# A change to a kernel

A Trainium2 kernel in raw Bass. Each change is traced through the code before it is run; then its result is given, and at the end why.

## The inputs

From the reference program:

~~~python
kernel_name = 'mk_decoder_postln_d1_seqx_r4_cb35d7'
~~~

The reference program's inputs, by name, type and shape:

~~~text
x: float32 [4, 1024, 256]
ctx_1024: float32 [4, 64, 256]
L0_attn_W_in: float32 [512, 256]
L0_attn_conv_w: float32 [256, 1, 5]
L0_attn_conv_b: float32 [256]
L0_attn_a_param: float32 [256]
L0_attn_W_out: float32 [256, 256]
L0_attn_ln_w: float32 [256]
L0_attn_ln_b: float32 [256]
L0_xattn_Wq: float32 [256, 256]
L0_xattn_Wk: float32 [256, 256]
L0_xattn_Wv: float32 [256, 256]
L0_xattn_gru_wih: float32 [768, 256]
L0_xattn_gru_whh: float32 [768, 256]
L0_xattn_gru_bih: float32 [768]
L0_xattn_gru_bhh: float32 [768]
L0_xattn_slot_norm_w: float32 [256]
L0_xattn_input_norm_w: float32 [256]
L0_ffn_gate_w: float32 [8, 256]
L0_ffn_expert_w: float32 [8, 256, 256]
~~~

## The kernel

This version passes the check below. Parts that the changes do not touch are left out, as marked.

~~~python
from contextlib import ExitStack
import concourse.bass as bass
from concourse import mybir
ALU = mybir.AluOpType
ACT = mybir.ActivationFunctionType
F32 = mybir.dt.float32
F32R = mybir.dt.float32r
I32 = mybir.dt.int32
AX_X = mybir.AxisListType.X
P = 128
BANK = 512
EPS_LN = 1e-5
EPS_RMS = 1e-6
EPS_ATTN = 1e-6
B = 4
ITERS = 3
RSQRT_SEED = 0x5F3759DF
PASSES = ((0, 0), (1, 0), (0, 1))
def decoder_layer(nc, x, xT, ctxT, vecs, w_inT, w_outT, wq, wkT, wvT, wihT, whhT, gateT, expertT,
                  lnw, lnb, ident_in, order_in, out, x1_dram):
    TOK, D = x.shape
    M = ctxT.shape[1] // B
    T = TOK // B
    C = D // P
    J = T // BANK
    TJ = BANK // P
    NT = T // P
    G3 = wihT.shape[1]
    E = gateT.shape[1]
# ... lines 30 to 34 left out
    U = J * C
    SCALE = float(D) ** -0.5
    ROW = D + 2
    REGION = P + TOK
# ... lines 39 to 41 left out
    TG = 3
# ... lines 43 to 45 left out
    assert C == 2 and J == 2 and TJ == 4 and 2 * M == P and vecs.shape[2] == NV
# ... lines 47 to 50 left out
    rows = nc.dram_tensor("sorted_rows", (E * REGION + P, ROW), F32, kind="Internal").ap()
    ew_dram = nc.dram_tensor("expert_plus", (D, E * D), F32, kind="Internal").ap()
    pads = rows[0:E * REGION].rearrange("(e r) d -> r e d", e=E)[0:P]
# ... lines 54 to 58 left out
    with root:
        def space(stack, side=None):
            def sb(name, shape, dt=F32):
                return stack.enter_context(nc.sbuf_tensor(name, shape, dt, side=side))
            return sb
        def sem(name):
            return root.enter_context(nc.semaphore(name))
        sb = space(root)
        psum = root.enter_context(nc.psum_tensor("psum", [P, 8, BANK], F32))
        alias = ExitStack()
        sba = space(alias)
        early_hi = sba("early_hi", [P, C * B * T])
        early_lo = sba("early_lo", [P, C * B * T + 2 * C * HALO])
        alias.close()
        slots = [sb("slots_hi", [P, C, B, T], F32R), sb("slots_lo", [P, C, B, T], F32R)]
        sb("slots_end", [P, 2 * C * HALO])
        full = sb("slots_full", [P, C, B, T])
# ... lines 76 to 85 left out
        s_hi, s_lo, sq_done, ssum_done = sem("s_hi"), sem("s_lo"), sem("sq_done"), sem("ssum_done")
# ... lines 87 to 117 left out
        x1_T, x1_ev, x1_hi, x1_lo = sem("x1_T"), sem("x1_ev"), sem("x1_hi"), sem("x1_lo")
# ... lines 119 to 121 left out
        ctx_sq, ctx_ms, ctx_act, ctx_n = sem("ctx_sq"), sem("ctx_ms"), sem("ctx_act"), sem("ctx_n")
        kv_scaled, neg_set = sem("kv_scaled"), sem("neg_set")
        k_mm, k_ev, v_mm, v_ev = sem("k_mm"), sem("k_ev"), sem("v_mm"), sem("v_ev")
        fold_mm, fold_ev = sem("fold_mm"), sem("fold_ev")
        vp_mm, vp_hi, vp_sub, vp_lo = sem("vp_mm"), sem("vp_hi"), sem("vp_sub"), sem("vp_lo")
        wh_hi, wh_lo = sem("wh_hi"), sem("wh_lo")
        bias_set = sem("bias_set")
        score_mm, topped, exped, inverted = sem("score_mm"), sem("topped"), sem("exped"), sem("inverted")
        stack_hi, stack_lo, d_mm, d_ln, d_rd = sem("stack_hi"), sem("stack_lo"), sem("d_mm"), sem("d_ln"), sem("d_rd")
        attn_done, at_hi, at_lo = sem("attn_done"), sem("at_hi"), sem("at_lo")
# ... lines 132 to 137 stand in the diff
        x1_in3 = [sem(f"x1_in3_{r}") for r in range(2)]
        e_half, s_half = sem("e_half"), sem("s_half")
        w_add, w_mid, d_dve, ew_in = sem("w_add"), sem("w_mid"), sem("d_dve"), sem("ew_in")
        corner_set, plus_out = sem("corner_set"), sem("plus_out")
        tile_mm, score_ev, row_ev, sq_ev = sem("tile_mm"), sem("score_ev"), sem("row_ev"), sem("sq_ev")
        route, rank_mm, dest_step, send_set = (
            sem("route"), sem("rank_mm"), sem("dest_step"), sem("send_set"))
        row_out = [sem(f"row_out_{g}") for g in range(5)]
        tab, base_set, more_set = sem("tab"), sem("base_set"), sem("more_set")
        gat_in = [sem(f"gat_in_{r}") for r in range(4)]
# ... lines 148 to 165 left out
        sbo("before_sums", [P, 2, T])
        stack_f = sbo("stack_f", [P, T])
# ... lines 168 to 170 left out
        inv = sb4("inv", [P, T])
        sc = sb4("sc", [P, T])
        stack = [sb4(f"stack{i}", [P, T], F32R) for i in range(2)]
# ... lines 174 to 177 left out
        at = [sb4(f"at{i}", [P, T], F32R) for i in range(3)]
# ... lines 179 to 192 left out
        Z_B, XN_B, S_B = 2, 5, 6
        TURNS = (0, 4, 1)
        PAIRS = ITERS * 2
        QU = 2 * U
        NB = 2 * J
        LAST = PAIRS - 1
        UL = QU * LAST
# ... lines 200 to 209 left out
        NSOON = 5 * TG
        NE = NSOON // TG
        NLAST = NTL - NSOON
# ... lines 213 to 234 left out
        def part(p):
            if p < NG - 1:
                return p % 2, slice(0, TG)
            return (NG - 1) % 2, slice(0, TG - 1) if p == NG - 1 else slice(TG - 1, TG)
# ... lines 239 to 242 left out
        def r_bank(u):
            return TURNS[2 * u % 3]
        def hn_bank(u):
            return TURNS[(2 * u + 1) % 3]
# ... lines 247 to 252 left out
        def blk(j):
            return slice(j * BANK, (j + 1) * BANK)
        def seq(k, h):
            return 2 * (k % 2) + h
        def place(q):
            return q // U, (q // C) % J, q % C
        def block_of(i):
            return i // J, blk(i % J)
# ... lines 261 to 272 left out
        gates = sb1("gates", [P, 2, C, T])
# ... lines 274 to 288 left out
        oidx = sbg("out_index", [P, 4, TG], I32)
        a_cnt, a_full, a_ends, a_first, a_from, a_rise = (
            sbg(f"soon_{name}", [P, E]) for name in ("cnt", "full", "ends", "first", "from", "rise"))
        a_passed = sbg("soon_passed", [P, NSOON, E])
        a_exp, a_row = sbg("soon_exp", [P, NSOON]), sbg("soon_row", [P, NSOON])
        a_base, a_off = sbg("soon_base", [P, NSOON], I32), sbg("soon_off", [P, NSOON], I32)
        ring.close()
        p2 = ExitStack()
        sb2 = space(p2, "right")
# ... lines 298 to 304 stand in the diff
            return v_ih[b // 2][:, b % 2, w, :]
        HG = G3 // 2
        BM = B * M
        CT = C * T
        H_AT, L_AT = 2 * CT, 2 * CT
        def matrix(flat, at_col, n):
            return flat[:, at_col:at_col + C * n].rearrange("p (c n) -> p c n", c=C)
        def by_tokens(v):
            return v.rearrange("p j (t d) -> p j t d", d=D)
        xF = [matrix(early_hi, CT, T), matrix(early_hi, H_AT + CT, T)]
        cvs = [matrix(early_lo, CT, T), full[:, :, B - 1, :]]
        val = matrix(early_lo, L_AT + CT, T + 2 * HALO)
# ... lines 317 to 326 left out
        GB, VB, OB = 0, 2, 4
        TBS = (6, 7, 0, 1)
        TAPS = K - 1
        H2 = NT // 2
        WINDOWS = ((0, 1, 1, 0), (0, 2, 2, 1), (1, 2, 0, 2), (0, 1, 3, 0), (1, 2, 0, 3), (0, 1, 4, 0), (1, 2, 0, 4))
        FIRST = (0, 1, 3, 5)
        SECOND = (1, 2, 4, 6)
        def turn_bank(i):
            return TBS[i % 4] if i < 2 * H2 else TBS[i % 2]
        def value_bank(i):
            return TBS[i % 2] if i < B else VB + i % 2
        def half(h):
            return slice(h * M, (h + 1) * M)
        def cols_of(j):
            return slice(j * BANK, (j + 1) * BANK)
        def tiles(j):
            return slice(j * TJ, (j + 1) * TJ)
        with nc.Block(no_gpsimd_drain=True) as block:
            @block.sync
            def _(sp):
# ... lines 347 to 359 left out
                def save(b):
                    for j in range(J):
                        sp.wait_ge(x1_ev, H2 * b + H2 // J * (j + 1))
# ... lines 363 to 386 left out
                sp.dma_start(rows[E * REGION:E * REGION + P], pad).then_inc(pad_saved, 16)
# ... lines 388 to 391 left out
                    save(b)
                def load_x1(i):
                    b, cols = block_of(i)
                    if 2 <= i < 6:
                        sp.wait_ge(w_add, i - 1)
                    if i >= 6:
                        sp.wait_ge(w_mid, i - 5)
                    sp.dma_start(x1b[:, i % 2], x1_f[:, :, b, cols]).then_inc(x1_in3[i % 2], 16)
                sp.wait_ge(rc_set, 8)
# ... lines 401 to 411 stand in the diff
                    sp.wait_ge(x1_saved[i], 16 * NB)
                for i in range(NB + 2):
                    load_x1(i)
                sp.wait_ge(tile_mm, 2 * NT)
                sp.wait_ge(plus_out, 16 * (C + 1))
                sp.dma_start(ew, chunks(ew_dram)).then_inc(ew_in, 16)
                for i in range(NB + 2, 2 * NB):
                    load_x1(i)
                def row_of(i):
                    at = a_base[0:1, i:i + 1] if i < NSOON else t_base[0:1, i - NSOON:i - NSOON + 1]
                    return sp.value_load(at)
                def gather(i, at_row, signal):
                    sp.dma_start(gat[:, i % (4 * TG), :], rows[bass.ds(at_row, P), :]).then_inc(signal, 16)
# ... lines 425 to 446 left out
            def _(act):
                def values(b, c):
# ... lines 449 to 458 left out
                    act.activation(cvs[b % 2][:, c, :], val[:, c, 0:T], ACT.Identity, bias=col(c, V_CB),
# ... lines 460 to 466 left out
                def window(w):
                    lo, hi, n1, n2 = WINDOWS[w]
# ... lines 469 to 474 left out
                    act.activation(rss[:, lo:hi], mvs[:, lo:hi, :, 1], ACT.Ln, bias=epsc[:, 2:3]).then_inc(ln_act, 1)
                    act.wait_ge(ln_act, 2 * w + 1)
                    act.activation(rss[:, lo:hi], rss[:, lo:hi], ACT.Exp, scale=-0.5).then_inc(ln_act, 1)
                def first_rows(b, lo=0, hi=NT):
                    act.wait_ge(off1, b + 1)
                    for t in range(lo, hi):
                        act.activation(res[:, b % 2, t, :], res[:, b % 2, t, :], ACT.Identity,
                                       bias=nms[:, 0, t:t + 1], scale=rss[:, 0, t:t + 1]).then_inc(n1_done, 1)
                def second_rows(b, lo=0, hi=NT):
                    act.wait_ge(off2, b + 1)
                    for t in range(lo, hi):
# ... lines 486 to 507 left out
                def keys_values():
# ... lines 509 to 511 left out
                    for c in range(C):
                        act.wait_ge(v_mm, c + 1)
                        twice = psum[:, OB + c, 0:BM].rearrange("p (b h m) -> p b h m", b=B, h=1).broadcast_to(
                            [P, B, 2, M])
# ... lines 516 to 521 left out
                def value_high(i):
                    b, h = i // 2, i % 2
                    act.wait_ge(vp_mm, i + 1)
                    act.activation(vp(0, b)[:, h * HG:(h + 1) * HG], psum[:, value_bank(i), 0:HG],
                                   ACT.Copy).then_inc(vp_hi, 1)
                def value_low(i):
                    b, h = i // 2, i % 2
                    act.wait_ge(vp_sub, i + 1)
                    act.activation(vp(1, b)[:, h * HG:(h + 1) * HG], psum[:, value_bank(i), 0:HG],
                                   ACT.Copy).then_inc(vp_lo, 1)
                def new_slots(b, lo=0, hi=H2):
                    if b == B - 1:
                        act.wait_ge(add_done, NT * B)
                    for q in range(lo, hi):
# ... lines 536 to 540 left out
                        act.activation(slots[0][:, :, b, tok_cols], turned, ACT.Copy).then_inc(x1_hi, 1)
# ... lines 542 to 549 left out
                def spread_roots(f, bank):
# ... lines 551 to 553 left out
                    act.activation(pair_banks(inv), psum[:, bank:bank + J, :], ACT.Copy).then_inc(rstd_done, 1)
# ... lines 555 to 618 left out
                def rms(f):
                    act.wait_ge(ss_mm, NB * (f - 1))
# ... lines 621 to 639 left out
                def r_gate(k, q):
                    c, u = q % C, QU * k + q
                    act.wait_ge(r_mm, u + 1)
                    if u > 2:
                        act.wait_ge(s_dve, u - 2)
                    act.activation(X(u), psum[:, r_bank(u), :], ACT.Sigmoid,
                                   bias=brz[:, c, 0:1]).then_inc(r_act, 1)
                def n_gate(k, q):
                    c, u = q % C, QU * k + q
                    act.wait_ge(t2_dve, u + 1)
                    act.activation(X(u), X(u), ACT.Tanh, bias=col(c, V_BIH + 2)).then_inc(n_act, 1)
                def z_gate(k, q):
                    c, u = q % C, QU * k + q
                    act.wait_ge(z_mm, u + 1)
                    if u > 2:
                        act.wait_ge(s_dve, u - 2)
                    act.activation(Z(u), psum[:, Z_B + u % 2, :], ACT.Sigmoid,
                                   bias=brz[:, c, 1:2]).then_inc(z_act, 1)
                def squares(k, m):
                    h, j = m // J, m % J
                    act.wait_ge(s_dve, QU * k + C * (m + 1))
                    act.wait_ge(ssum_done, NB * k + m)
                    act.activation(sqb[:], full[:, :, seq(k, h), blk(j)], ACT.Square).then_inc(sq_done, 1)
# ... lines 663 to 740 left out
                for k in range(1, LAST):
# ... lines 742 to 775 left out
                    if not later:
                        act.wait_ge(d_mm, PAIRS)
                        act.wait_ge(at_lo, 2 * PAIRS)
# ... lines 779 to 834 left out
            def _(pool):
                def add_bias(b):
                    for q in range(H2):
                        j, a = 2 * q // TJ, 2 * q % TJ
                        part = xts[b][:, j, a:a + 2, :]
                        pool.wait_ge(res_done, H2 * b + q + 1)
# ... lines 841 to 854 left out
                pool.memset(val[:, :, HALO + T:], 0.0).then_inc(consts_set, 1)
# ... lines 856 to 871 left out
                def difference(k, q):
# ... lines 873 to 879 left out
                    pool.tensor_tensor(DF(u), full[:, c, seq(k, h), blk(j)], X(u), ALU.subtract).then_inc(d_pool, 1)
                def add_squares(k, m):
                    n = NB * k + m
                    if m == 2:
                        pool.wait_ge(at_lo, 2 * k + 3)
                    pool.wait_ge(sq_done, n + 1)
                    if k > 0:
                        pool.wait_ge(ss_mm, NB * k)
                    pool.tensor_tensor(ssb[:, m, :], sqb[:, 0, :], sqb[:, 1, :], ALU.add).then_inc(ssum_done, 1)
                def low(k, m, c):
                    h, j = m // J, m % J
                    b = seq(k, h)
                    pool.wait_ge(s_hi, NB * k + m + 1)
                    last = pool.tensor_tensor(slots[1][:, c, b, blk(j)], full[:, c, b, blk(j)],
                                              slots[0][:, c, b, blk(j)].bitcast(F32), ALU.subtract)
                    if c == C - 1:
                        last.then_inc(s_lo, 1)
                def add_x1(i):
                    b, cols = block_of(i)
                    pool.wait_ge(x1_in3[i % 2], 16 * (i // 2 + 1))
                    pool.wait_ge(s_dve, UL - QU + C * (i + 1))
# ... lines 901 to 987 left out
            def _(pe):
                def project(b, lo=0, hi=C):
                    pe.wait_ge(x_in[b % 2], 16 * (b // 2 + 1))
                    for c in range(lo, hi):
                        n = C * b + c
                        for bank, done, free, at_col in ((VB, val_mm, val_ev, D + c * P), (GB, gate_mm, gate_ev, c * P)):
                            if n == 0 and bank == GB:
                                pe.wait_ge(g1_in, 16)
                            for j in range(J):
# ... lines 997 to 1000 left out
                                for k in range(C):
                                    last = pe.matmul(psum[:, bank + j, :], wi[:, k, at_col:at_col + P],
                                                     xF[b % 2][:, k, cols_of(j)], start=k == 0, stop=k == C - 1)
                                last.then_inc(done, 1)
                def output(b, lo=0, hi=NT):
# ... lines 1006 to 1008 left out
                    for t in range(lo, hi):
                        q = t // 2
                        if t % 2 == 0 and H2 * b + q > 1:
                            pe.wait_ge(res_done, H2 * b + q - 1)
                        if b == 1 and t == 0:
                            pe.wait_ge(v_ev, C)
                        for k in range(C):
                            last = pe.matmul(psum[:, OB + q % 2, (t % 2) * D:(t % 2 + 1) * D],
                                             gates[:, b % 2, k, t * P:(t + 1) * P], wo[:, k, :],
                                             start=k == 0, stop=k == C - 1)
                        last.then_inc(out_mm, 1)
                def transposes(b, lo=0, hi=NT):
# ... lines 1021 to 1024 left out
                    for t in range(lo, hi):
# ... lines 1026 to 1033 left out
                        for c in range(C):
                            at_col = c * D + (t % 2) * P
                            last = pe.matmul(psum[:, turn_bank(i), at_col:at_col + P],
                                             res[:, b % 2, t, c * P:(c + 1) * P], ident[:], is_transpose=True,
                                             start=t % 2 == 0 and c == 0, stop=b > 1, skip_group_check=True)
                        last.then_inc(x1_T, 1)
                def low_parts(b):
                    for q in range(H2):
                        i = H2 * b + q
                        pe.wait_ge(x1_hi, i + 1)
                        pe.matmul(psum[:, turn_bank(i), :].rearrange("p (c n) -> p c n", c=C), neg[:],
                                  slots[0][:, :, b, 2 * q * P:2 * (q + 1) * P], start=False, stop=True,
                                  skip_group_check=True).then_inc(x1_rest, 1)
                def context_square():
                    pe.wait_ge(ctx_sq, 1)
                    for c in range(C):
                        last = pe.matmul(psum[:, TBS[1], 0:BM], mean_f[:], kT[:, c, :], start=c == 0, stop=c == C - 1)
                    last.then_inc(ctx_ms, 1)
                def keys_and_values():
                    pe.wait_ge(ctx_n, C)
                    pe.wait_ge(kv_scaled, 2 * C)
                    pe.wait_ge(res_done, H2)
                    for banks, w, done in ((TBS, wk_r, k_mm), ((OB, OB + 1), wv_r, v_mm)):
                        for c in range(C):
                            for k in range(C):
                                last = pe.matmul(psum[:, banks[c], 0:BM], w[:, k, c * P:(c + 1) * P], cx[:, k, :],
                                                 start=k == 0, stop=k == C - 1)
                            last.then_inc(done, 1)
                def folded():
                    pe.wait_ge(k_ev, C)
                    pe.wait_ge(wq_in, 16)
                    for c in range(C):
                        for k in range(C):
                            last = pe.matmul(psum[:, TBS[c], 0:BM], wq_r[:, k, c * P:(c + 1) * P], kT[:, k, :],
                                             start=k == 0, stop=k == C - 1)
                        last.then_inc(fold_mm, 1)
                def value_input(i):
# ... lines 1071 to 1080 left out
                    for k in range(C):
                        last = pe.matmul(psum[:, value_bank(i), 0:HG], v_sb[:, k, b].rearrange("p h m -> p (h m)"),
                                         wih_r[:, k, h * HG:(h + 1) * HG], start=k == 0, stop=k == C - 1)
                    last.then_inc(vp_mm, 1)
                def value_rest(i):
                    b, h = i // 2, i % 2
                    pe.wait_ge(vp_hi, i + 1)
                    pe.matmul(psum[:, value_bank(i), 0:HG], neg[:], vp(0, b)[:, h * HG:(h + 1) * HG],
                              start=False, stop=True, skip_group_check=True).then_inc(vp_sub, 1)
                def spread(f, bank):
                    pe.wait_ge(rr_act, 4 * f + 4)
                    if f == 0:
                        pe.wait_ge(res_done, H2 * (B - 1))
                    else:
                        pe.wait_ge(x1_hi, H2 * B)
                    for t in range(NT):
                        for h in range(2):
                            root = rrs[:, 2 * f + h, t:t + 1].broadcast_to([P, M])
                            last = pe.matmul(psum[half(h), bank + t // TJ, t % TJ * P:(t % TJ + 1) * P], root, ident[:],
                                             start=True, stop=True)
                    last.then_inc(rr_mm, 1)
                def half_scores(f, bank):
                    for j in range(J):
                        for c in range(C):
                            for h in range(2):
                                b = seq(f, h)
                                last = pe.matmul(psum[half(h), bank + j, :], fold[:, c, b, :],
                                                 full[:, c, b, cols_of(j)], start=c == 0, stop=c == C - 1)
                        last.then_inc(score_mm, 1)
                def first_scores(f, bank):
                    pe.wait_ge(fold_ev, C)
                    pe.wait_ge(x1_ev, 2 * H2 * (f + 1))
                    pe.wait_ge(rstd_done, f + 1)
                    if f == 0:
                        pe.wait_ge(x1_low, H2 + 2)
                    half_scores(f, bank)
                def first_sums():
                    pe.wait_ge(stack_lo, 1)
                    for j in range(J):
                        for h in range(2):
                            mine = half(h)
                            last = pe.matmul(psum[mine, S_B + j, :], ones_h[mine, mine].bitcast(F32),
                                             stack_f[mine, cols_of(j)], start=True, stop=True)
                    last.then_inc(d_mm, 1)
                def first_hidden(q, gate, bank):
                    if gate == 0:
                        pe.wait_ge(x1_low, 2 * H2 - 1 + q)
# ... lines 1128 to 1131 left out
                    pairs = [(wh[w][:, i, gate * D + c * P:gate * D + (c + 1) * P], slots[d][:, i, seq(0, h), blk(j)])
# ... lines 1133 to 1179 left out
                def mean_squares(f):
                    pe.wait_ge(ssum_done, NB * (f - 1))
                    pe.wait_ge(d_ln, f)
                    for j in range(J):
                        for h in range(2):
                            pe.matmul(psum[half(h), S_B + j, :], mean_f[:, 0:M], ssb[:, J * h + j, :],
                                      start=True, stop=True).then_inc(ss_mm, 1)
                def scores(f):
                    pe.wait_ge(s_dve, QU * (f - 1))
                    pe.wait_ge(ss_ln, f - 1)
                    half_scores(f, S_B)
                def sums(f):
                    pe.wait_ge(stack_lo, f + 1)
                    for j in range(J):
                        for d in range(2):
                            last = pe.matmul(psum[:, S_B + j, :], ones_h[:], stack[d][:, blk(j)],
                                             start=d == 0, stop=d == 1)
                    last.then_inc(d_mm, 1)
                def gate_mean():
                    pe.wait_ge(gw_in, 16 * (C + 1))
                    pe.wait_ge(d_ln, PAIRS)
                    for c in range(C):
                        last = pe.matmul(psum[:, S_B, 0:E], mean_f[:], eyeg[:, c, P:P + E], start=c == 0, stop=c == C - 1)
                    last.then_inc(g_mean, 1)
                def token_bank(n):
# ... lines 1205 to 1211 left out
                    if n == 30:
                        pe.wait_ge(r_act, UL + QU)
                    if n == 31:
                        pe.wait_ge(t2_dve, UL + QU)
                def token_part(n, c):
                    return psum[:, BANK_OF[n], c * CW:(c + 1) * CW]
                def token_cols(n, w):
                    return slice((n % w) * P, (n % w + 1) * P)
                def token_tile(n):
# ... lines 1221 to 1229 left out
                    for c in range(C):
                        last = pe.matmul(token_part(n, c), full[:, c, b, token_cols(n, NT)], eyeg[:, c, :],
                                         start=True, stop=True)
                    last.then_inc(tile_mm, 1)
                def late_input(n):
# ... lines 1235 to 1237 left out
                    for c in range(C):
                        pe.matmul(token_part(n, c), x1b[:, i % 2, c, token_cols(n, TJ)], eyeg[:, c, :],
                                  start=c == 0, stop=False, skip_group_check=True)
                def late_slots(n):
                    b, i = n // NT, n // TJ
                    for c in range(C):
                        if c == 0:
                            pe.wait_ge(s_dve, UL + QU - 1)
                        elif n % TJ < TJ // 2:
                            pe.wait_ge(s_half, 1)
                        else:
                            pe.wait_ge(s_dve, UL + QU)
                        last = pe.matmul(token_part(n, c), full[:, c, b, token_cols(n, NT)], eyeg[:, c, :],
                                         start=False, stop=True, skip_group_check=True)
                    last.then_inc(tile_mm, 1)
                def ranks(g):
                    n = GROUPS[g][1]
                    pe.wait_ge(route, 7 * (g + 1))
                    if RANK_AFTER[g] is None:
                        pe.wait_ge(t_dve, UL + QU - 1)
# ... lines 1258 to 1266 left out
                def unit(k, q, between=None):
                    h, j, c = place(q)
                    b, u = seq(k, h), QU * k + q
                    between = between or {}
                    begun, late = u < 2, u == QU
                    def hidden(gate):
                        return [(wh[w][:, i, gate * D + c * P:gate * D + (c + 1) * P], slots[d][:, i, b, blk(j)])
                                for i in range(C) for w, d in PASSES]
                    def update(gate):
                        return [(vp(w, b)[:, gate * D + c * P:gate * D + (c + 1) * P],
                                 at[(2 * k + h) % 3][:, blk(j)]) for w in range(2)]
                    def run(bank, pairs, start=True, stop=True):
                        for i, (w, d) in enumerate(pairs):
                            last = pe.matmul(psum[:, bank, :], w, d, start=start and i == 0,
                                             stop=stop and i == len(pairs) - 1, skip_group_check=begun or late)
                        return last
                    if u > 1:
                        pe.wait_ge(t_dve, u - 1)
                    if u == QU:
                        pe.wait_ge(x1_lo, H2)
                    if u == QU + U:
                        pe.wait_ge(x1_lo, 2 * H2)
                    if q == 0 and k > 1:
                        pe.wait_ge(s_hi, NB * (k - 1))
                        pe.wait_ge(s_lo, NB * (k - 1))
                    if not begun:
                        run(r_bank(u), hidden(0), stop=False)
                    if late:
                        pe.wait_ge(r_act, u)
                        run(hn_bank(u), hidden(2)).then_inc(hn_mm, 1)
                        pe.wait_ge(z_act, u - 1)
                        run(Z_B + u % 2, hidden(1), stop=False)
                    if q % U == 0:
                        pe.wait_ge(at_lo, 2 * k + h + 1)
                    run(r_bank(u), update(0), start=False).then_inc(r_mm, 1)
                    if "R" in between:
                        between["R"]()
                    if not late:
                        if u > 0:
                            pe.wait_ge(r_act, u)
                        else:
                            pe.wait_ge(res_done, H2 * B)
                        run(hn_bank(u), hidden(2)).then_inc(hn_mm, 1)
                    if "HN" in between:
                        between["HN"]()
                    if u > 0:
                        pe.wait_ge(t2_dve, u)
                    run(XN_B, update(2)).then_inc(xn_mm, 1)
                    if "XN" in between:
                        between["XN"]()
                    if u > 1:
                        pe.wait_ge(z_act, u - 1)
                    if not begun and not late:
                        run(Z_B + u % 2, hidden(1), stop=False)
# ... lines 1321 to 1326 stand in the diff
                        pe.wait_ge(gat_first[t], 16)
                    elif t == 0:
                        pe.wait_ge(gat_in[g % 4], 16 * TG * len([o for o in range(g % 4, g + 1, 4) if o != NE]))
                    if i == 0:
                        pe.wait_ge(t_dve, UL + QU)
                    elif i < NSOON:
                        pe.wait_ge(turn_ev, i)
                    else:
                        pe.wait_ge(base_set, 2)
                        pe.wait_ge(turn_ev, i - 1)
                    for c in range(C):
                        last = pe.transpose(turned(i)[:, c * P:(c + 1) * P],
                                            gat[:, i % (4 * TG), c * P:(c + 1) * P], ident[:])
                    last.then_inc(turn_mm, 1)
                def offset_of(i):
# ... lines 1342 to 1345 left out
                    at = a_off[0:1, i:i + 1] if i < NSOON else t_off[0:1, i - NSOON:i - NSOON + 1]
                    return pe.value_load(at)
                def expert(i, off):
                    pe.wait_ge(turn_ev, i + 1)
                    if i == 0:
                        pe.wait_ge(ew_in, 16)
                        pe.wait_ge(z_act, UL + QU - 1)
                    if i == 1:
                        pe.wait_ge(z_act, UL + QU)
# ... lines 1355 to 1362 left out
                    for c in range(C):
                        last = pe.matmul(expert_out(i), wT[:, i % TG, c, :], ew[:, c, bass.ds(off, D)],
                                         start=c == 0, stop=c == C - 1)
                    last.then_inc(y_mm, 1)
                unit(0, 0)
                unit(0, 1, {"R": lambda: transposes(2, TJ, NT)})
                unit(0, 2, {"XN": lambda: transposes(B - 1, 0, TJ)})
                unit(0, 3, {"XN": lambda: transposes(B - 1, TJ, NT)})
                unit(0, 4, {"R": lambda: spread(1, S_B)})
                first_scores(1, S_B)
# ... lines 1373 to 1389 stand in the diff
                            token_tile(n)
                    return run_tiles
                def ranks_then(g, n):
                    def both():
                        ranks(g)
                        token_tile(n)
                    return both
                gate_mean()
                unit(LAST - 1, 7, {"XN": tiles_after(0, 1)})
                token_tile(2)
                unit(LAST, 0, {"R": tiles_after(3), "HN": tiles_after(4), "XN": tiles_after(5)})
                token_tile(6)
                unit(LAST, 1, {"R": tiles_after(7), "HN": tiles_after(8), "XN": tiles_after(9)})
                token_tile(10)
                unit(LAST, 2, {"R": ranks_then(0, 11), "HN": tiles_after(12), "XN": tiles_after(13)})
                token_tile(14)
                unit(LAST, 3, {"R": tiles_after(15), "HN": tiles_after(16), "XN": tiles_after(17)})
                token_tile(18)
                unit(LAST, 4, {"R": ranks_then(1, 19), "XN": tiles_after(20)})
                token_tile(21)
                token_tile(22)
                unit(LAST, 5, {"R": tiles_after(23), "ZH": lambda: ranks(2)})
                unit(LAST, 6, {"XN": tiles_after(24)})
                token_tile(25)
                unit(LAST, 7, {"R": tiles_after(26), "HN": tiles_after(27)})
# ... lines 1415 to 1435 left out
            def _(dve):
                def tap_step(b, c, i):
# ... lines 1438 to 1441 left out
                    dve.scalar_tensor_tensor(out=cvs[b % 2][:, c, :], in0=val[:, c, i + 1:i + 1 + T],
# ... lines 1443 to 1447 left out
                def scan(b, c):
# ... lines 1449 to 1457 left out
                    dve.tensor_tensor_scan(out=gates[:, b % 2, c, :], data0=acol[:, c:c + 1].broadcast_to([P, T]),
                                           data1=cvs[b % 2][:, c, :], initial=0.0, op0=ALU.mult,
                                           op1=ALU.add).then_inc(scanned, 1)
                def residual_part(b, q):
# ... lines 1462 to 1469 left out
                    dve.wait_ge(res_done, H2 * b + q + 1)
                    for t in (2 * q, 2 * q + 1):
                        dve.bn_stats(st6[:, t, :], res[:, b % 2, t, :]).then_inc(bn1, 1)
                    if q == H2 - 1:
# ... lines 1474 to 1476 left out
                def residual(b):
                    for q in range(H2):
                        residual_part(b, q)
                def offsets(w):
                    lo, hi, n1, n2 = WINDOWS[w]
# ... lines 1482 to 1492 left out
                def lows(b, lo=0, hi=H2):
                    for q in range(lo, hi):
                        i = H2 * b + q
                        tok_cols = slice(2 * q * P, 2 * (q + 1) * P)
                        dve.wait_ge(x1_hi, i + 1)
                        dve.tensor_tensor(slots[1][:, :, b, tok_cols], full[:, :, b, tok_cols],
                                          slots[0][:, :, b, tok_cols].bitcast(F32), ALU.subtract).then_inc(x1_lo, 1)
                def second(b, lo=0, hi=J):
                    for j in range(lo, hi):
# ... lines 1502 to 1506 left out
                        dve.wait_ge(xb_done, H2 * b + H2 // J * (j + 1))
# ... lines 1508 to 1511 left out
                    if hi == J:
# ... lines 1513 to 1515 left out
                def hidden_parts():
                    dve.wait_ge(w2_in, 16)
                    dve.tensor_copy(wh[0][:], whh_r).then_inc(wh_hi, 1)
                    dve.wait_ge(wh_hi, 1)
                    dve.tensor_tensor(wh[1][:], whh_r, wh[0][:].bitcast(F32), ALU.subtract).then_inc(wh_lo, 1)
# ... lines 1521 to 1542 left out
                def first_attention(h):
                    mine, other = half(h), half(1 - h)
                    dve.tensor_copy(at[h][mine, :], sc[mine, :]).then_inc(at_hi, 1)
                    dve.wait_ge(at_hi, h + 1)
                    dve.tensor_tensor(at[h][other, :], sc[mine, :], at[h][mine, :].bitcast(F32),
                                      ALU.subtract).then_inc(at_lo, 1)
# ... lines 1549 to 1597 left out
                def tops(f):
                    dve.wait_ge(rstd_done, f + 1)
                    dve.wait_ge(at_lo, 2 * f)
# ... lines 1601 to 1620 left out
                def spread_attention(f, h):
                    n = 2 * f + h
                    a = at[n % 3]
                    mine, other = half(h), half(1 - h)
                    if n > 2:
                        dve.wait_ge(z_mm, U * (n - 2))
                    dve.tensor_copy(a[mine, :], sc[mine, :]).then_inc(at_hi, 1)
                    dve.wait_ge(at_hi, n + 1)
                    dve.tensor_tensor(a[other, :], sc[mine, :], a[mine, :].bitcast(F32),
                                      ALU.subtract).then_inc(at_lo, 1)
                def hidden_part(k, q):
                    c, u = q % C, QU * k + q
                    dve.wait_ge(r_act, u + 1)
                    dve.wait_ge(hn_mm, u + 1)
                    dve.scalar_tensor_tensor(out=X(u), in0=psum[:, hn_bank(u), :], scalar=col(c, V_BHH + 2), in1=X(u),
                                             op0=ALU.add, op1=ALU.mult).then_inc(t_dve, 1)
                def input_part(k, q):
                    u = QU * k + q
                    dve.wait_ge(t_dve, u + 1)
                    dve.wait_ge(xn_mm, u + 1)
                    dve.tensor_tensor(X(u), psum[:, XN_B, :], X(u), ALU.add).then_inc(t2_dve, 1)
                def candidate(k, q):
                    hidden_part(k, q)
                    input_part(k, q)
                def mix(k, q, between=None):
                    h, j, c = place(q)
                    u = QU * k + q
                    if k == LAST and q > 2:
                        dve.wait_ge(n_act, u + 1)
                        dve.tensor_tensor(DF(u), full[:, c, seq(k, h), blk(j)], X(u), ALU.subtract).then_inc(d_dve, 1)
# ... lines 1651 to 1655 left out
                    dve.wait_ge(z_act, u + 1)
                    if q == 0 and k < 2:
                        dve.wait_ge(x1_saved[k], 16 * NB)
                    dve.tensor_tensor(Z(u), Z(u), DF(u), ALU.mult).then_inc(e_dve, 1)
                    dve.wait_ge(e_dve, u + 1)
                    dve.tensor_tensor(full[:, c, seq(k, h), blk(j)], X(u), Z(u), ALU.add).then_inc(s_dve, 1)
                def mix_last(between):
# ... lines 1663 to 1670 left out
                    dve.wait_ge(z_act, u + 1)
                    first, second = slice(0, BANK // 2), slice(BANK // 2, BANK)
                    dve.tensor_tensor(Z(u)[:, first], Z(u)[:, first], DF(u)[:, first], ALU.mult).then_inc(e_half, 1)
                    dve.wait_ge(e_half, 1)
                    dve.tensor_tensor(state[:, first], X(u)[:, first], Z(u)[:, first], ALU.add).then_inc(s_half, 1)
# ... lines 1676 to 1678 left out
                def high(k, m):
                    h, j = m // J, m % J
                    dve.wait_ge(s_dve, QU * k + C * (m + 1))
                    dve.tensor_copy(slots[0][:, :, seq(k, h), blk(j)],
                                    full[:, :, seq(k, h), blk(j)]).then_inc(s_hi, 1)
# ... lines 1684 to 1741 left out
                def add_block(i):
                    b, cols = block_of(i)
                    dve.wait_ge(x1_in3[i % 2], 16 * (i // 2 + 1))
                    dve.wait_ge(s_dve, UL - QU + C * (i + 1))
# ... lines 1746 to 1802 left out
                def last_climbs(link):
                    both = [P, 2, NLAST, E]
                    link(dve.tensor_tensor(
                        climbs, passed.rearrange("p (a i) e -> p a i e", a=1).broadcast_to(both),
                        rises.rearrange("p a (i e) -> p a i e", i=1).broadcast_to(both), ALU.mult))
# ... lines 1808 to 1858 left out
                candidate(0, 0)
                second(3, 1, 2)
                offsets(6)
                candidate(0, 1)
                settle(0, 0)
                first_attention(1)
                candidate(0, 2)
                settle(0, 1)
                lows(2, 0, H2 // 2)
                candidate(0, 3)
                settle(0, 2)
                lows(2, H2 // 2, H2)
                candidate(0, 4)
                settle(0, 3)
                tops(1)
                candidate(0, 5)
                weights(1)
                settle(0, 4)
                candidate(0, 6)
                settle(0, 5)
                attention(1)
                spread_attention(1, 0)
                candidate(0, 7)
                settle(0, 6)
                for k in range(1, LAST):
                    later = k + 2 < PAIRS
                    candidate(k, 0)
                    settle(k - 1, QU - 1)
                    if k == 1:
                        lows(B - 1, 0, H2 // 2)
                    candidate(k, 1)
# ... lines 1890 to 1900 stand in the diff
                    settle(k, 3)
                    candidate(k, 5)
                    settle(k, 4)
                    candidate(k, 6)
                    settle(k, 5)
                    attention(k + 1)
                    if not later:
                        gate_centre()
                    spread_attention(k + 1, 0)
                    candidate(k, 7)
                    if not later:
                        spread_attention(LAST, 1)
# ... lines 1913 to 1916 left out
                settle(LAST - 1, QU - 1)
# ... lines 1918 to 2055 left out
def kernel(x, ctx_1024, L0_attn_W_in, L0_attn_conv_w, L0_attn_conv_b, L0_attn_a_param, L0_attn_W_out, L0_attn_ln_w,
# ... lines 2057 to 2065 left out
    rows = x_.reshape(-1, d)
# ... lines 2067 to 2095 left out
~~~

## The check

Each version is built for the chip and then run in the instruction-level simulator with its race detector on. The run must end, and the outputs must be finite and agree with the reference within bounds. A version can fail by a data race, a semaphore race, a deadlock, NaN or inf, wrong values, a read of memory that it has not written, or a refusal by the build. The simulator fills memory that was never written with NaN and refuses most reads of bytes that still belong to an earlier tile.

## Change 1, to the kernel above

~~~diff
--- before.py
+++ after.py
@@ -132,6 +132,8 @@
         r_mm, hn_mm, xn_mm, z_mm = sem("r_mm"), sem("hn_mm"), sem("xn_mm"), sem("z_mm")
         r_act, z_act, n_act, t_dve, t2_dve = sem("r_act"), sem("z_act"), sem("n_act"), sem("t_dve"), sem("t2_dve")
         d_pool, e_dve, s_dve = sem("d_pool"), sem("e_dve"), sem("s_dve")
+        low_rows = sem("low_rows")
+        at_copied = [sem(f"at_copied_{h}") for h in range(2)]
         ss_mm, ss_ln, rstd_done = sem("ss_mm"), sem("ss_ln"), sem("rstd_done")
         rc_set, gw_in, g_mean, g_set = (
             sem("rc_set"), sem("gw_in"), sem("g_mean"), sem("g_set"))
@@ -298,7 +300,8 @@
         wh = [sb2(f"w_hh{i}", [P, C, G3], F32R) for i in range(2)]
         fold = sb2("fold", [P, C, B, M])
         neg = sb2("neg", [P, P], F32R)
-        sb2("value_place", [P, 3 * C * B * M - P])
+        at_x = sb2("at_copy", [P, T], F32R)
+        sb2("value_place", [P, 3 * C * B * M - P - T])
         v_ih = [sb2(f"v_ih_pair{i}", [P, 2, 2, G3], F32R) for i in range(2)]
         brz = sb2("brz", [P, C, 2])
         def vp(w, b):
@@ -401,11 +404,25 @@
                 for c in range(C):
                     sp.dma_start(corner[:, c], corners(expertT, c), allow_slow_non_contiguous=True).then_inc(gw_in, 16)
                 sp.dma_start(eyeg[:, :, P:P + E], chunks(gateT)).then_inc(gw_in, 16)
+                def copy_attention(k, h):
+                    n = 2 * k + h
+                    sp.wait_ge(at_hi, n + 1)
+                    if k > 1:
+                        sp.wait_ge(z_mm, U * (n - 1))
+                    sp.dma_start(at_x[half(1 - h), :].bitcast(F32),
+                                 at[n % 3][half(h), :].bitcast(F32)).then_inc(at_copied[h], 16)
+                copy_attention(1, 0)
                 sp.dma_start(ew_dram, expertT).then_inc(plus_out, 16)
                 sp.wait_ge(plus_out, 16)
+                copy_attention(1, 1)
+                copy_attention(2, 0)
                 sp.wait_ge(corner_set, 1)
                 for c in range(C):
                     sp.dma_start(corners(ew_dram, c), corner[:, c], allow_slow_non_contiguous=True).then_inc(plus_out, 16)
+                copy_attention(2, 1)
+                for k in range(3, LAST):
+                    for h in range(2):
+                        copy_attention(k, h)
                 sp.wait_ge(ss_mm, NB * (PAIRS - 2))
                 sp.wait_ge(ssum_done, NB * (PAIRS - 2))
                 for i in range(2):
@@ -1321,6 +1338,131 @@
                     if "ZH" in between:
                         between["ZH"]()
                     run(Z_B + u % 2, update(1), start=False).then_inc(z_mm, 1)
+                def both(lows, highs):
+                    low = high = None
+                    for i in range(max(len(lows), len(highs))):
+                        if i < len(lows):
+                            bank, w, d, start = lows[i]
+                            low = pe.matmul(psum[:, bank, :], w, d, start=start, stop=False, skip_group_check=True)
+                        if i < len(highs):
+                            bank, w, d, start = highs[i]
+                            high = pe.matmul(psum[:, bank, :], w, d, start=start, stop=True, skip_group_check=True)
+                    return low, high
+                def split_unit(k, q, before, between=None, last=False):
+                    h, j, c = place(q)
+                    b, u = seq(k, h), QU * k + q
+                    n_split = u - QU
+                    between = between or {}
+                    r, hn, z, a = r_bank(u), hn_bank(u), Z_B + u % 2, at[(2 * k + h) % 3]
+                    lo, hi = half(0), half(1)
+                    x_before, z_before = before
+                    def cols(gate):
+                        return slice(gate * D + c * P, gate * D + (c + 1) * P)
+                    def hidden(bank, gate, rows):
+                        return [(bank, wh[w][rows, i, cols(gate)], slots[d][rows, i, b, blk(j)],
+                                 rows == lo and (i, w, d) == (0, 0, 0)) for i in range(C) for w, d in PASSES]
+                    def update(bank, gate, rows, with_low):
+                        first = [(bank, vp(0, b)[rows, cols(gate)], a[rows, blk(j)], rows == lo and gate == 2)]
+                        high_part = a if rows == half(h) else at_x
+                        return first + [(bank, vp(1, b)[rows, cols(gate)], high_part[rows, blk(j)], False)][0:with_low]
+                    r_hid, hn_lo = hidden(r, 0, lo), hidden(hn, 2, lo)
+                    r_hi, hn_hi = hidden(r, 0, hi) + update(r, 0, hi, 0), hidden(hn, 2, hi)
+                    nz = len(z_before)
+                    swapped = q == 0
+                    if u == QU + U:
+                        pe.wait_ge(x1_lo, 2 * H2)
+                    if q == 0:
+                        pe.wait_ge(s_hi, NB * (k - 1))
+                        pe.wait_ge(s_lo, NB * (k - 1))
+                    if swapped:
+                        pe.wait_ge(r_act, u)
+                        one, two = hn_lo, r_hid
+                    else:
+                        pe.wait_ge(t_dve, u - 1)
+                        one, two = r_hid, hn_lo
+                    if x_before:
+                        pe.wait_ge(low_rows, 4 * n_split - 5)
+                    low, high = both(one[0:2], x_before)
+                    if x_before:
+                        high.then_inc(xn_mm, 1)
+                        pe.wait_ge(low_rows, 4 * n_split - 4)
+                    low, high = both(one[2:], z_before[0:4])
+                    if swapped:
+                        low.then_inc(low_rows, 1)
+                        pe.wait_ge(t_dve, u - 1)
+                        low, high = both(two[0:nz - 4], z_before[4:])
+                        two = two[nz - 4:]
+                        high.then_inc(z_mm, 1)
+                    if q % U == 0:
+                        pe.wait_ge(at_lo, 2 * k + h + 1)
+                    if q % U == 0 or u == QU + 1:
+                        pe.wait_ge(at_copied[h], 16 * k)
+                    if not swapped:
+                        low, high = both(update(r, 0, lo, 1), z_before[4:6])
+                        low.then_inc(low_rows, 1)
+                        pe.wait_ge(r_act, u)
+                        low, high = both(two[0:max(nz - 6, 1)], z_before[6:])
+                        two = two[max(nz - 6, 1):]
+                        if z_before:
+                            high.then_inc(z_mm, 1)
+                    if "R" in between:
+                        between["R"]()
+                    if swapped:
+                        pe.wait_ge(low_rows, 4 * n_split - 3)
+                        two = two + update(r, 0, lo, 1)
+                        highs, rest = hn_hi + r_hi, ()
+                        n = len(two)
+                        low, high = both(two, hn_hi[0:n])
+                        low.then_inc(low_rows, 1)
+                        highs = hn_hi[n:]
+                    else:
+                        pe.wait_ge(low_rows, 4 * n_split - 3)
+                        n = len(two)
+                        low, high = both(two, r_hi[0:n])
+                        low.then_inc(low_rows, 1)
+                        highs = r_hi[n:]
+                    if last:
+                        low, high = both([], highs)
+                        high.then_inc(r_mm, 1)
+                        pe.wait_ge(low_rows, 4 * n_split - 2)
+                        low, high = both([], hn_hi)
+                        high.then_inc(hn_mm, 1)
+                        pe.wait_ge(t2_dve, u)
+                        for w in range(2):
+                            mm = pe.matmul(psum[:, XN_B, :], vp(w, b)[:, cols(2)], a[:, blk(j)], start=w == 0,
+                                           stop=w == 1, skip_group_check=True)
+                        mm.then_inc(xn_mm, 1)
+                        pe.wait_ge(z_act, u - 1)
+                        pairs = [(wh[w][:, i, cols(1)], slots[d][:, i, b, blk(j)]) for i in range(C) for w, d in PASSES]
+                        pairs = pairs + [(vp(w, b)[:, cols(1)], a[:, blk(j)]) for w in range(2)]
+                        for i, (w, d) in enumerate(pairs):
+                            mm = pe.matmul(psum[:, z, :], w, d, start=i == 0, stop=i == len(pairs) - 1,
+                                           skip_group_check=True)
+                        mm.then_inc(z_mm, 1)
+                        return [], []
+                    pe.wait_ge(t2_dve, u)
+                    low, high = both(update(XN_B, 2, lo, 0), highs[0:1])
+                    low.then_inc(low_rows, 1)
+                    highs = highs[1:]
+                    if "XN" in between:
+                        between["XN"]()
+                    pe.wait_ge(z_act, u - 1)
+                    z_lo = hidden(z, 1, lo) + update(z, 1, lo, u % 2)
+                    n = len(highs)
+                    low, high = both(z_lo[0:n], highs)
+                    if swapped:
+                        if n:
+                            high.then_inc(hn_mm, 1)
+                        pe.wait_ge(low_rows, 4 * n_split - 2)
+                        low, high = both(z_lo[n:], r_hi)
+                        high.then_inc(r_mm, 1)
+                    else:
+                        high.then_inc(r_mm, 1)
+                        pe.wait_ge(low_rows, 4 * n_split - 2)
+                        low, high = both(z_lo[n:], hn_hi)
+                        high.then_inc(hn_mm, 1)
+                    low.then_inc(low_rows, 1)
+                    return update(XN_B, 2, hi, 1), hidden(z, 1, hi) + update(z, 1, hi, 1 - u % 2)
                 def turn(i):
                     g, t = i // TG, i % TG
                     if g == NE:
@@ -1373,17 +1515,20 @@
                 unit(0, 5)
                 unit(0, 6, {"XN": lambda: sums(1)})
                 unit(0, 7)
+                rest = [], []
                 for k in range(1, LAST):
-                    unit(k, 0)
-                    unit(k, 1)
-                    unit(k, 2, {"HN": lambda: mean_squares(k + 1)})
-                    scores(k + 1)
-                    unit(k, 3)
-                    unit(k, 4)
-                    unit(k, 5, {"XN": lambda: sums(k + 1)})
-                    unit(k, 6)
+                    if k == 1:
+                        unit(k, 0)
+                    else:
+                        rest = split_unit(k, 0, rest)
+                    rest = split_unit(k, 1, rest)
+                    rest = split_unit(k, 2, rest, {"R": lambda: mean_squares(k + 1)})
+                    rest = split_unit(k, 3, rest, {"R": lambda: scores(k + 1)})
+                    rest = split_unit(k, 4, rest)
+                    rest = split_unit(k, 5, rest, {"XN": lambda: sums(k + 1)})
+                    rest = split_unit(k, 6, rest, last=k + 2 == PAIRS)
                     if k + 2 < PAIRS:
-                        unit(k, 7)
+                        rest = split_unit(k, 7, rest)
                 def tiles_after(*these):
                     def run_tiles():
                         for n in these:
@@ -1890,11 +2035,11 @@
                     settle(k, 0)
                     if k == 1:
                         lows(B - 1, H2 // 2, H2)
+                    spread_attention(k, 1)
                     candidate(k, 2)
-                    spread_attention(k, 1)
                     settle(k, 1)
+                    candidate(k, 3)
                     tops(k + 1)
-                    candidate(k, 3)
                     settle(k, 2)
                     candidate(k, 4)
                     weights(k + 1)
~~~

### Trace

1. Hunks in order.
 - Semaphores `low_rows` and `at_copied[0..1]` are added.
 - `at_x` [P,T] F32R is cut out of `value_place`, which shrinks by T.
 - SP gains `copy_attention`, a DMA from a half of `at[n%3]` to the other half of `at_x`.
 - PE gains `both` and `split_unit`, with matmuls on partitions 0-63 and 64-127 (banks 0, 4, 1 for R/HN, 2-3 for Z, 5 for XN).
 - The PE loop for k in 1..4 uses `split_unit`; `mean_squares` and `scores` move to its "R" slots.
 - DVE runs `spread_attention(k, 1)` before `candidate(k, 2)`, and `tops(k + 1)` after `candidate(k, 3)`.
 Constants: C=J=2, U=4, QU=8, NB=4, PAIRS=6, LAST=5.

2. Space. `value_place` was 3·2·4·64−128 = 1408 words; it becomes 384 and `at_x` takes 1024. The total is unchanged. What shares those bytes in other scopes is in left-out lines.

3. Can `copy_attention` overwrite `at_x` while PE reads it? Copy (k,h) replaces copy (k−1,h), group n−2, whose units end at U(n−1). For k=2, h=0: n=4 and the wait is `z_mm` ≥ 12, so units through u=11 are done. PE had already waited for `at_copied[0]` ≥ 16 at u=9. The matmuls finish in program order, so the last Z matmul covers the earlier reads. The source half is written before `at_hi`, and the later DVE write goes to the other half. Reuse of `at[n%3]` waits for `z_mm` of the old group, which follows PE's `at_copied` wait. This closes.

4. Arithmetic of `update`. The two `vp(0)` halves are always taken, and `vp(1)` times the high part must appear once per gate. R: lo 1, hi 0. XN: lo 0, hi 1. Z: lo `u % 2`, hi `1 - u % 2`. Each sums to one. `at_x[half(1 - h)]` holds the high part where `a` does not. Start flags occur only on the first low-row matmul of each bank, so the high rows add to it.

5. Row tiles sharing a bank. The Trainium skill's PSUM page says two TensorE writes from different row tiles into one bank must not overlap. Each unit raises `low_rows` four times. For u=9, n_split=1: R lo gives 1, HN lo 2, XN lo 3, Z lo 4. The R highs wait for 4·1−3=1 and the HN highs for 2. In u=10 the XN highs wait for 4·2−5=3 and the Z highs for 4. Each pair inside `both` names different banks. Bank reuse: r(u) takes hn(u−2)'s bank under `t_dve` ≥ u−1; hn(u) takes r(u−1)'s under `r_act` ≥ u; XN waits for `t2_dve` ≥ u; Z for `z_act` ≥ u−1. Closed.

6. First split trip, u=9 (k=1, q=1), not swapped, `rest` empty. `one` = 6 R lows and `two` = 6 HN lows. After `two[0:1]`, 5 remain; `r_hi` = 6+1 = 7. `both(two, r_hi[0:5])` leaves 2 highs. One goes beside XN lo and one remains, so n=1 and `high.then_inc(r_mm, 1)` has an object. Then `both(z_lo[1:], hn_hi)` raises `hn_mm`. Both counts rise by one.

7. Middle trip, not swapped, nz=8: `max(nz - 6, 1)` = 2, `two` leaves 4, and highs go from 3 to 2 after the XN step. `r_mm` is still raised. With nz=7 this equals step 6. `z_before` is cut 4, 2, rest, so `z_mm` is raised.

8. Swapped trip: q=0, first at k=2, u=16. The previous unit is u=15, odd, so its Z highs are 6 + `update(z, 1, hi, 0)` = 6+1 = 7, and nz=7. `one` = 6 HN lows: two beside the XN highs, four beside `z_before[0:4]`, then `low_rows`. `both(two[0:3], z_before[4:])` uses three R lows and raises `z_mm`. `two` keeps 3 R lows, then `two = two + update(r, 0, lo, 1)` makes 5. `hn_hi` = `hidden(hn, 2, hi)` = 6 entries. `n = len(two)` = 5, so `highs = hn_hi[5:]` holds one entry.

9. Which line then raises `hn_mm` for u=16? `both(update(XN_B, 2, lo, 0), highs[0:1])` issues that last HN high; only `low.then_inc(low_rows, 1)` follows. `highs = highs[1:]` is empty. At the Z step n=0, so the guard `if n: high.then_inc(hn_mm, 1)` does nothing. The rest of the swapped branch raises `r_mm` and `low_rows`. No increment of `hn_mm` exists for unit 16. Every swapped unit has nz=7, since its predecessor index is always odd, so this does not depend on timing.

10. Consequence. Units 0..15 leave `hn_mm` at 16. DVE `hidden_part(2, 0)` waits for `hn_mm` ≥ 17. Could unit 17's increment satisfy it late? In `split_unit(2, 1)` the increment comes at the end, after `pe.wait_ge(t2_dve, u)` with u=17. `t2_dve` = 17 needs `input_part(2, 0)`, which waits for `t_dve` ≥ 17, which comes from that same `hidden_part(2, 0)`. So PE waits for DVE and DVE for PE: a closed cycle.

11. Remaining places. The moved `mean_squares` now waits for `ssum_done` before `r_mm(k,2)`, and moved `tops` follows `r_act(k,3)`; ACT's order inside k is left out, so nothing is concluded. SP's wait on `corner_set` before `copy_attention(2, 1)` rests on left-out Pool lines.

12. Weighing. The k=1 trips show counts, banks and `at_x` ordered on the printed lines. The missing `hn_mm` at u=16 is certain on every schedule and closes a cycle between PE and DVE. The forecast is a deadlock, first met in pair k=2.

Verdict before the run: it deadlocks (chance of passing: 4 in 100).

### Result

The version deadlocked.

~~~text
DeadlockException: Deadlock detected!
simulate(): machine quiescent with 42 timeline(s) still parked — deadlock:
  core 0 I-122: parked on SemWait { wait: SyncWait { sync_type: semaphore, id: 184, ant_name: Some("at_hi"), wait_mode: sem_ge_imm, wait_value: Some(6), wait_reg: None }, receive_overhead_ns: 0 }
  core 0 I-1815: parked on SemWait { wait: SyncWait { sync_type: semaphore, id: 192, ant_name: Some("n_act"), wait_mode: sem_ge_imm, wait_value: Some(17), wait_reg: None }, receive_overhead_ns: 8 }
  core 0 I-3507: parked on SemWait { wait: SyncWait { sync_type: semaphore, id: 194, ant_name: Some("t2_dve"), wait_mode: sem_ge_imm, wait_value: Some(17), wait_reg: None }, receive_overhead_ns: 29 }
~~~

## Trying a fix

Steps 9 and 10 found it. The parked `t2_dve` ≥ 17 matches the PE wait in `split_unit(2, 1)`; `n_act` ≥ 17 and `at_hi` ≥ 6 fit its consequences. The message names three of 42 timelines. Unit 16's last HN high must carry `hn_mm` where it is issued.

~~~diff
--- before.py
+++ after.py
@@ -1445,4 +1445,6 @@
                     low.then_inc(low_rows, 1)
                     highs = highs[1:]
+                    if swapped and not highs:
+                        high.then_inc(hn_mm, 1)
                     if "XN" in between:
                         between["XN"]()
~~~

In units 16, 24 and 32 the matmul beside the XN low is the sixth HN high, so `hn_mm` rises there exactly once; the later guard has n=0 and adds nothing. `low_rows` is unchanged. The wait in `hidden_part(2, 0)` can then end. SP had already passed `corner_set`, and pair 1 exercised the moved `mean_squares` and `scores`. A second fault may hide in the swapped bank order, or in the `last` branch of pair 4, but the printed waits cover both. Chance of passing: 80 in 100.

The patched version passed the check.

The run confirms the cause: with only this increment added, the version passes, though it was not run on a chip. The patch cures the fault; it adds no wait, so the interleaving and the `at_x` copies stay whole and nothing is given up. The first unit of a pair is split only for k=2 to 4, and this one line serves units 16, 24 and 32. No other printed place needs mending.

## Why change 1 failed

The rule is the code's own: a wait on `hn_mm`, which rises by one at a time, needs as many increments as its value. The kernel before the change tied the signal to the work with `run(hn_bank(u), hidden(2)).then_inc(hn_mm, 1)`, so no slice length could drop it. A chip would hang too (not run), since no instruction that PE can still reach raises the semaphore to 17.

The trace in hindsight. The forecast was right, by the real cause. Steps 8 and 9 decided it, and step 10 closed the cycle.

Two sentences are too broad. Step 5 says that each unit raises `low_rows` four times, but the unit with `last=True` returns after raising it twice. No printed line waits on `low_rows` after that unit, so nothing turns on it. Step 4's sentence on start flags is too broad for the same unit: its XN and Z groups start on a matmul over all the rows, and no separate high-row matmuls follow in them, so nothing turns on that either.

Step 11 left ACT's order, and Pool's `corner_set`, open because their lines are left out. SP's wait on `at_hi` 6 fits `copy_attention(2, 1)`, which stands after the wait on `corner_set`. The patched version passed with the moved `mean_squares` and `tops`, so neither stops the simulator.

To carry over. When matmuls of one group are dealt out over several interleaved calls by slice lengths, count the list through each branch and check that the call issuing its last element carries the group's increment, above all where a remainder reaches zero.
